# A change to a kernel

A Trainium2 kernel in Tile. Each change is traced through the code before it is run; then its result is given, and at the end why.

## The kernel

This version passes the check below. Parts that the changes do not touch are left out, as marked.

~~~python
import math
from contextlib import ExitStack
import concourse.bass as bass
import concourse.tile as tile
from concourse import mybir
from concourse.masks import make_identity
from concourse._compat import with_exitstack
F32 = mybir.dt.float32
F32R = mybir.dt.float32r
AF = mybir.ActivationFunctionType
ALU = mybir.AluOpType
AX = mybir.AxisListType
PSUM = bass.MemoryType.PSUM
B, N, D, P = 2, 1024, 256, 128
NT = N // P
H, HD = 16, 16
FF = 4 * D
R = 8
HALF = N // 2
_VEC = [("bm", 12), ("bc", 4), ("dd", 2), ("b01", 8), ("b02", 2),
        ("n1", 2), ("f1b", 4), ("qb", 2), ("kb", 2), ("vb", 2), ("pb", 2), ("n2", 2), ("f2b", 4), ("b11", 8),
        ("l2g", 2), ("l2b", 2), ("b21", 2),
        ("l3g", 2), ("l3b", 2), ("bg", 2), ("bb", 2), ("bq", 4), ("t", 4)]
_VOFF = {}
# ... lines 25 to 28 left out
NVEC = _o
@with_exitstack
def kernel_body(
# ... lines 32 to 53 left out
    wgb: bass.AP,
    wqkv: bass.AP,
    wp3: bass.AP,
    out: bass.AP,
    upto: int = 3,
):
    nc = tc.nc
    V, S, G, T = nc.vector, nc.scalar, nc.gpsimd, nc.tensor
    cp = ctx.enter_context(tc.tile_pool(name="const", bufs=1))
    ps = ctx.enter_context(tc.tile_pool(name="ps", bufs=1, space=PSUM))
    sm = ctx.enter_context(tc.tile_pool(name="small", bufs=4))
    cnt = [0]
    def uid(s):
        cnt[0] += 1
        return f"{s}_{cnt[0]}"
    rp = ctx.enter_context(tc.tile_pool(name="ring", bufs=2))
    def big(dt, name):
        return rp.tile([P, 1024], dt, tag="big", name=uid(name), bufs=10)
    def psA():
        return ps.tile([P, 1024], F32, tag="A", name=uid("psA"), bufs=2)
    def psB():
        return ps.tile([P, 512], F32, tag="B", name=uid("psB"), bufs=3)
    def psC():
        return ps.tile([P, 512], F32, tag="C", name=uid("psC"), bufs=1)
    def flat(ap):
        return ap.rearrange("p a b -> p (a b)")
    def bc_mid(ap, n):
        return ap.unsqueeze(1).to_broadcast([ap.shape[0], n, ap.shape[1]])
    def bc_last(ap, n):
        return ap.unsqueeze(len(ap.shape)).to_broadcast(list(ap.shape) + [n])
    ident = cp.tile([P, P], F32, name="ident")
    make_identity(nc, ident)
    xt = []
    xv = [x[b].rearrange("(t p) d -> p t d", p=P) for b in range(B)]
    for b in range(B):
        xt.append(cp.tile([P, NT, D], F32, name=f"x{b}"))
    nc.sync.dma_start(xt[0][:, 0:4, :], xv[0][:, 0:4, :])
    vt = cp.tile([P, NVEC], F32, name="vt")
    nc.scalar.dma_start(vt, vec)
    nc.sync.dma_start(xt[0][:, 4:8, :], xv[0][:, 4:8, :])
    def vc(n):
        o, c = _VOFF[n]
        return vt[:, o : o + c]
    tT = vc("t").rearrange("p (c b) -> p c b", c=2)
    nhalf = cp.tile([P, 8], F32, name="nhalf")
    V.memset(nhalf, -0.5)
    onesm = cp.tile([P, P], F32, name="onesm")
    V.memset(onesm, 1.0)
    def rstd_of(var, eps, scale=1.0):
        n = var.shape[-1]
        a = sm.tile([P, n], F32, tag=f"rs{n}", name=uid("rs"))
        V.tensor_scalar(a, var, scale, eps, ALU.mult, ALU.add)
        r = sm.tile([P, n], F32, tag=f"rp{n}", name=uid("rp"))
        G.tensor_tensor(r, a, nhalf[:, :n], ALU.pow)
        return r
    def cond_mm(dst, w, nchunk, rhs):
        pt = psB()
        nb = rhs.shape[-1]
        for o in range(nchunk):
            for k in range(2):
                T.matmul(pt[:, o * nb : (o + 1) * nb], w[:, k, o * P : (o + 1) * P], rhs[:, k, :], start=k == 0, stop=k == 1)
        return pt[:, : nchunk * nb].rearrange("p (o b) -> p o b", b=nb)
    def cond_vec(name, w, nchunk, bias, rhs=None):
        pt = cond_mm(None, w, nchunk, tT if rhs is None else rhs)
        nb = pt.shape[-1]
        d = cp.tile([P, nchunk, nb], F32, name=name)
        V.tensor_tensor(d, pt, bc_last(bias, nb), ALU.add)
        return d
    def vmul(name, a, b):
        d = cp.tile(list(a.shape), F32, name=name)
        V.tensor_tensor(d, a, b, ALU.mult)
        return d
    def vop(name, a, b, op):
        d = cp.tile(list(a.shape), F32, name=name)
        V.tensor_tensor(d, a, b, op)
        return d
    def plus1(name, a):
        d = cp.tile(list(a.shape), F32, name=name)
        V.tensor_scalar(d, a, 1.0, None, ALU.add)
        return d
    def bcast_rows(dst, v):
        nb = v.shape[-1]
        for b in range(nb):
            pt = psB()
            for c in range(2):
                e = sm.tile([P, P], F32, tag="bce", bufs=1, name=uid("bce"))
# ... lines 140 to 142 left out
    def layer_norm(pool, xb, nt=4):
        st = sm.tile([P, nt, 6], F32, tag="bst", name=uid("bst"))
        mv = sm.tile([P, nt, 2], F32, tag="bmv", name=uid("bmv"))
        for t in range(nt):
            V.bn_stats(st[:, t, :], xb[:, t, :])
            V.bn_aggr(mv[:, t, :], st[:, t, :])
        r = rstd_of(mv[:, :, 1], 1e-5)
        xn = pool.tile([P, nt, D], F32, tag="xn", name=uid("xn"))
        for t in range(nt):
            V.tensor_scalar(xn[:, t, :], xb[:, t, :], mv[:, t, 0:1], r[:, t : t + 1], ALU.subtract, ALU.mult)
        return xn
    def rms_norm(pool, xb, nt=4):
        ss = sm.tile([P, nt], F32, tag="rms", name=uid("rms"))
        xn = pool.tile([P, nt, D], F32, tag="xn", name=uid("xn"))
# ... lines 157 to 161 left out
        return xn
    def to_feat(xn, c):
        pt = psB()
        for t in range(4):
            T.transpose(pt[:, t * P : (t + 1) * P], xn[:, t, c * P : (c + 1) * P], ident)
        return pt
    def split(hi, lo, v, eh=None, el=None):
        (eh or V).tensor_copy(hi, v)
        (el or V).tensor_tensor(lo, v, hi.bitcast(F32), ALU.subtract)
    def feat_split(pool, xn, a, sh):
        hl = pool.tile([P, 2, 2, 512], F32R, tag="act", name=uid("act"))
        for c in range(2):
            pt = to_feat(xn, c)
            v = pool.tile([P, 512], F32, tag="v", bufs=3, name=uid("v"))
            S.activation(v, pt, AF.Identity, bias=sh[:, c : c + 1], scale=a[:, c : c + 1])
            split(hl[:, c, 0, :], hl[:, c, 1, :], v)
        return hl
    def mm3(o, terms):
        n = len(terms) * 3
        i = 0
        for lh, ll, rh, rl in terms:
            for l, r in ((lh, rh), (lh, rl), (ll, rh)):
                T.matmul(o, l, r, start=i == 0, stop=i == n - 1)
                i += 1
    wq_t = cp.tile([P, 2, 1536], F32R, name="wq_t")
    rowst = cp.tile([P, 3, D], F32, name="rowst")
    gB = cp.tile([P, 2, D], F32, name="gB")
    bB = cp.tile([P, 2, D], F32, name="bB")
    wp3_t = cp.tile([P, 2, 512], F32R, name="wp3_t")
    blocks = [(b, h) for b in range(B) for h in range(2)]
    def xblk(b, h):
        return xt[b][:, 4 * h : 4 * h + 4, :]
    def weave(main, side, every=1, per=1):
        i = 0
        for _ in main:
            i += 1
            if i % every == 0:
                for _ in range(per):
                    next(side, None)
    def drain(g):
        for _ in g:
            pass
    def chain(*gs):
        for g in gs:
            yield from g
    def ffn(preps, w1, w2, b1, gelu, finish):
        hl = {0: preps(0)}
        hs = {}
        def U(i, f):
            pt = psB()
            fs = slice(f * P, (f + 1) * P)
            mm3(pt, [(w1[0][:, k, fs], w1[1][:, k, fs], hl[i][:, k, 0, :], hl[i][:, k, 1, :]) for k in range(2)])
            g = rp.tile([P, 512], F32, tag="v", bufs=3, name=uid("g"))
            S.activation(g, pt, gelu, bias=b1[:, f : f + 1])
            ht = big(F32R, "h").rearrange("p (i n) -> p i n", i=2)
            split(ht[:, 0, :], ht[:, 1, :], g)
            hs[i, f] = ht
        def Vt(i, po, t, f):
            ts = slice(t * P, (t + 1) * P)
            h = hs[i, f]
            for n, (l, r) in enumerate(((0, 0), (0, 1), (1, 0))):
                T.matmul(po[:, t, :], h[:, l, ts], w2[r][:, f, :], start=f == 0 and n == 0, stop=f == 7 and n == 2)
        U(0, 0)
        U(0, 1)
        for i in range(4):
            po = psA().rearrange("p (t d) -> p t d", t=4)
            for f in range(2, 8):
                U(i, f)
                for t in (0, 2):
                    Vt(i, po, t, f - 2)
                if f == 3 and i < 3:
                    hl[i + 1] = preps(i + 1)
                yield
            for t in (0, 2):
                Vt(i, po, t, 6)
            if i < 3:
                U(i + 1, 0)
                yield
                U(i + 1, 1)
            for t in (0, 2):
                Vt(i, po, t, 7)
            yield
            for t in (1, 3):
                for f in range(8):
                    Vt(i, po, t, f)
                yield
            finish(i, po)
    sL3 = ExitStack()
    wpA = sL3.enter_context(tc.tile_pool(name="wA", bufs=1, reuse_waits="tile"))
    w1_t = wpA.tile([P, 2, 2048], F32R, tag="w1", name="w1_0")
    w2_t = wpA.tile([P, 2, 2048], F32R, tag="w2", name="w2_0")
    pL1 = wpA.tile([P, 1, D], F32, name="pL1")
    rGF = wpA.tile([P, B, D], F32, name="rGF")
    rGFB = wpA.tile([P, B, D], F32, name="rGFB")
    w4 = [wpA.tile([R, 4, D], F32, name=f"w4_{b}") for b in range(B)]
    a12 = wpA.tile([P, 2, 2, 2, R], F32, name="a12")
    def stage(name):
        return wpA.tile([P, 1024], F32, tag="stage", name=uid(name), bufs=3)
    def split_gen(dst, src, n):
        for j in range(0, n, 1024):
            e = min(j + 1024, n)
            st = stage("ws")
            nc.sync.dma_start(st[:, : e - j], src[:, j:e])
            h = dst[:, 0, j:e]
            S.copy(h, st[:, : e - j])
            G.tensor_tensor(dst[:, 1, j:e], st[:, : e - j], h.bitcast(F32), ALU.subtract)
            yield
    def wview(t, k):
        return [t[:, i, :].rearrange("p (k n) -> p k n", k=k) for i in range(2)]
    def wstage(src, name, n=512):
        st = stage(name)[:, : 2 * n].rearrange("p (k n) -> p k n", k=2)
        nc.sync.dma_start(st, src)
        return st
    sL0 = ExitStack()
    p0 = sL0.enter_context(tc.tile_pool(name="L0", bufs=1, reuse_waits="tile"))
    s5t = cp.tile([P, 3], F32, name="s5t")
    nc.scalar.dma_start(s5t, s5v)
    wms = [wstage(wm[:, :, i * 512 : (i + 1) * 512], "wm") for i in range(3)]
    sb = p0.tile([P, 2, D], F32, name="sb")
    nc.scalar.dma_start(sb, s5b)
    sc = p0.tile([P, 2, D], F32, name="sc")
# ... lines 283 to 290 left out
    def c1(n, w=1):
        return cp.tile([P, w], F32, name=n)
# ... lines 293 to 295 left out
    S.activation(rr, lre, AF.Exp, scale=dt_)
# ... lines 297 to 300 left out
    MAGIC = 12582912.0
# ... lines 302 to 312 left out
    S.activation(csk, q1, AF.Sin, scale=0.5)
# ... lines 314 to 335 left out
    bb_ = p0.tile([P, 2, D], F32, name="bbar")
# ... lines 337 to 340 left out
    bT = p0.tile([P, 2, 2, P], F32, name="bT")
    pt = psB()
# ... lines 343 to 347 left out
        xb = xblk(b, h)
        xn = layer_norm(rp, xb)
# ... lines 350 to 354 left out
    ct = p0.tile([P, N], F32, name="ct")
    sn = p0.tile([P, N], F32, name="sn")
# ... lines 357 to 359 left out
    tr1 = rp.tile([P, 512], F32, tag="v", bufs=3, name="tr1")
    tr2 = rp.tile([P, 512], F32, tag="v", bufs=3, name="tr2")
    for k in range(10):
        n = 2 ** k
        ck, sk = csk[:, k : k + 1], snk[:, k : k + 1]
# ... lines 365 to 373 left out
    rG, rGD, rGS = (p0.tile([P, B, D], F32, name=n) for n in ("rG", "rGD", "rGS"))
# ... lines 375 to 378 left out
    for b in range(B):
        w = p0.tile([P, 2, D], F32, name=f"wab{b}")
# ... lines 381 to 391 left out
    def s5b(b, h, ux):
        u, xn = ux
        xb = xblk(b, h)
        hs = slice(h * HALF, (h + 1) * HALF)
# ... lines 396 to 408 left out
        if h == 0:
            zprev[b] = cp.tile([P, 1], F32, name=f"zl{b}")
# ... lines 411 to 416 left out
        xb = xblk(b, h)
        po = psA().rearrange("p (t d) -> p t d", t=4)
# ... lines 419 to 438 left out
    L = {}
    def prep_l1():
        wf = wstage(wf1, "wf1")
        fl1 = cond_vec("fl1", wf, 4, vc("f1b"))
        L["a1"] = vmul("a1", plus1("fl1p", fl1[:, 0:2, :]), bc_last(vc("n1"), 2))
        L["s1"] = fl1[:, 2:4, :]
        yield
        yield from split_gen(wq_t[:, :, 0:1024], wqk, 1024)
        wv_ = wstage(wvt, "wv", D)
        wp_ = wstage(wpj, "wp", D)
        wvp = wq_t[:, :, 1024:1536].rearrange("p i (k n) -> p i k n", k=2)
        for m in range(2):
            pt = psB()
            for k in range(2):
                T.matmul(pt[:, :D], wv_[:, k, m * P : (m + 1) * P], wp_[:, k, :], start=k == 0, stop=k == 1)
            S.copy(wvp[:, 0, m, :], pt[:, :D])
            V.tensor_tensor(wvp[:, 1, m, :], pt[:, :D], wvp[:, 0, m, :].bitcast(F32), ALU.subtract)
            yield
        pbv = cond_vec("pbv", wp_, 2, vc("pb"), vc("vb").unsqueeze(2))
        bcast_rows(pL1, pbv)
        yield
        wf = wstage(wf2, "wf2")
        fl2 = cond_vec("fl2", wf, 4, vc("f2b"))
        L["a2"] = vmul("a2", plus1("fl2p", fl2[:, 0:2, :]), bc_last(vc("n2"), 2))
        L["s2"] = fl2[:, 2:4, :]
        yield
    def prep_l3():
        wgs = wstage(wgb, "wg")
        gam = cond_vec("gam", wgs[:, :, 0:D], 2, vc("bg"))
        bet = cond_vec("bet", wgs[:, :, D : 2 * D], 2, vc("bb"))
        yield
        L["a3"] = vmul("a3", gam, bc_last(vc("l3g"), 2))
        s3 = vmul("s3a", gam, bc_last(vc("l3b"), 2))
        L["s3"] = vop("s3", s3, bet, ALU.add)
        bcast_rows(gB, L["a3"])
        yield
        bcast_rows(bB, L["s3"])
        yield
        yield from split_gen(wp3_t, wp3, 512)
    def prep_l2():
        w21s = wstage(w21, "w21", D)
        def colsum(v):
            pt = psB()
            for k in range(2):
                T.matmul(pt[:, 0:2], onesm, v[:, k, :], start=k == 0, stop=k == 1)
            return pt[:, 0:2].unsqueeze(1).to_broadcast([P, 2, 2])
        cen = cp.tile([P, 2, 2], F32, name="cen")
        V.scalar_tensor_tensor(cen, colsum(tT), -1.0 / D, tT, ALU.mult, ALU.add)
        csq = vmul("csq", cen, cen)
        cvar = cp.tile([P, 2, 2], F32, name="cvar")
        V.tensor_scalar(cvar, colsum(csq), 1.0 / D, 1e-5, ALU.mult, ALU.add)
        crs = cp.tile([P, 2, 2], F32, name="crs")
        G.tensor_tensor(crs, cvar, nhalf[:, 0:4].rearrange("p (a b) -> p a b", a=2), ALU.pow)
        yield
        V.tensor_tensor(cen, cen, crs, ALU.mult)
        V.tensor_tensor(cen, cen, bc_last(vc("l2g"), 2), ALU.mult)
        V.tensor_tensor(cen, cen, bc_last(vc("l2b"), 2), ALU.add)
        hpre = cond_vec("hpre", w21s, 2, vc("b21"), cen)
        hT = cp.tile([P, 2, 32], F32, name="hT")
        V.memset(hT, 0.0)
        S.activation(hT[:, :, 0:2], hpre, AF.Gelu)
        yield
        for b in range(B):
            nc.scalar.dma_start(w4[b], b22)
        for rd in range(4):
            sts = []
            for g in range(4):
                sts.append(wstage(w22[4 * rd + g], "w22"))
            pt = psB()
            for g in range(4):
                for k in range(2):
                    T.matmul(pt[32 * g : 32 * g + 32, :], hT[:, k, :], sts[g][:, k, :], start=k == 0, stop=k == 1)
            wrow = rp.tile([P, 512], F32, tag="v", bufs=3, name=uid("wrow"))
            V.tensor_copy(wrow, pt)
            for b in range(B):
                wr = rp.tile([R, D], F32, tag="wr", bufs=1, name=uid("wr"))
                for r in range(R):
                    src = 32 * (r // 2) + b
                    nc.sync.dma_start(wr[r : r + 1, :], wrow[src : src + 1, (r % 2) * D : (r % 2 + 1) * D])
                V.tensor_tensor(w4[b][:, rd, :], w4[b][:, rd, :], wr, ALU.add)
            yield
        pt = psB()
        for b in range(B):
            for i in range(2):
                for c in range(2):
                    o = ((b * 2 + i) * 2 + c) * R
                    T.transpose(pt[:, o : o + R], w4[b][:, 2 * i, c * P : (c + 1) * P], ident[:R, :R])
        V.tensor_copy(a12.rearrange("p b i c r -> p (b i c r)"), pt[:, : 8 * R])
        yield
    def prep_ff0(i):
        b, h = blocks[i]
        xb = xblk(b, h)
        xn = layer_norm(rp, xb)
        hl = feat_split(rp, xn, af[:, :, b], bf[:, :, b])
        G.tensor_tensor(xb, xb, bc_mid(rGFB[:, b, :], 4), ALU.add)
        return hl
    def fin_ff0(i, po):
        b, h = blocks[i]
        xb = xblk(b, h)
        tmp = big(F32, "tmp").rearrange("p (t d) -> p t d", t=4)
        V.tensor_tensor(tmp, po, bc_mid(rGF[:, b, :], 4), ALU.mult)
        V.tensor_tensor(xb, tmp, xb, ALU.add)
    side = chain(prep_l1(), prep_l3(), prep_l2())
    weave(ffn(prep_ff0, wview(w1_t, 2), wview(w2_t, 8), vc("b01"), AF.Gelu_apprx_tanh, fin_ff0), side)
    drain(side)
    if upto == 0:
        for b in range(B):
            nc.sync.dma_start(out[b].rearrange("(t p) d -> p t d", p=P), xt[b])
        sL3.close()
        return
    sL1 = ExitStack()
    p1 = sL1.enter_context(tc.tile_pool(name="L1", bufs=1, reuse_waits="tile"))
    wqk_v = wview(wq_t[:, :, 0:1024], 2)
    wvp = wq_t[:, :, 1024:1536].rearrange("p i (k n) -> p i k n", k=2)
    def l1_norm(b, h):
        xb = xblk(b, h)
        xn = rms_norm(rp, xb)
        hl = feat_split(rp, xn, L["a1"][:, :, b], L["s1"][:, :, b])
        G.tensor_tensor(xb, xb, bc_mid(pL1[:, 0, :], 4), ALU.add)
        return hl
    def l1_qkv(hls):
        qk = {}
        vv = p1.tile([P, 2, NT, D], F32R, tag="vv", name=uid("vv"))
        for f in (2, 3, 0, 1):
            for h in range(2):
                pt = psB()
                fs = slice(f * P, (f + 1) * P)
                hl = hls[h]
                mm3(pt, [(wqk_v[0][:, k, fs], wqk_v[1][:, k, fs], hl[:, k, 0, :], hl[:, k, 1, :]) for k in range(2)])
                bias = (vc("qb") if f < 2 else vc("kb"))[:, f % 2 : f % 2 + 1]
                o = big(F32R, "qk").rearrange("p (i n) -> p i n", i=2)
                S.activation(o[:, 0, :], pt, AF.Identity, bias=bias)
                V.scalar_tensor_tensor(o[:, 1, :], pt, bias, o[:, 0, :].bitcast(F32), ALU.add, ALU.subtract)
                qk[f, h] = o
        for h in range(2):
            hl = hls[h]
            for t2 in range(2):
                pt = psB()
                for j in range(2):
                    t = 2 * t2 + j
                    ts = slice(t * P, (t + 1) * P)
                    mm3(pt[:, j * D : (j + 1) * D], [(hl[:, k, 0, ts], hl[:, k, 1, ts], wvp[:, 0, k, :], wvp[:, 1, k, :]) for k in range(2)])
                t0_ = 4 * h + 2 * t2
                hi = flat(vv[:, 0, t0_ : t0_ + 2, :])
                S.copy(hi, pt)
                V.tensor_tensor(flat(vv[:, 1, t0_ : t0_ + 2, :]), pt, hi.bitcast(F32), ALU.subtract)
        return qk, vv
    def l1_scores(q, qk):
        pa = psA()
        h, t = q // 4, q % 4
        ts = slice(t * P, (t + 1) * P)
        for n in range(2):
            mm3(pa[:, n * 512 : (n + 1) * 512], [(qk[k, h][:, 0, ts], qk[k, h][:, 1, ts], qk[2 + k, n][:, 0, :], qk[2 + k, n][:, 1, :]) for k in range(2)])
        m = sm.tile([P, 1], F32, tag="m", name=uid("m"))
        V.tensor_reduce(m, pa, AX.X, ALU.max)
        nm = sm.tile([P, 1], F32, tag="nm", name=uid("nm"))
        V.tensor_scalar(nm, m, -0.0625, None, ALU.mult)
        pe = big(F32, "pe")
        rs = sm.tile([P, 1], F32, tag="rsum", name=uid("rsum"))
        S.activation(pe, pa, AF.Exp, bias=nm, scale=0.0625, accum_out=rs)
        ri = sm.tile([P, 1], F32, tag="ri", name=uid("ri"))
        V.reciprocal(ri, rs)
        return pe, ri
    def l1_tr(pe):
        pT = p1.tile([P, 2, 1024], F32R, tag="pT", name=uid("pT"), bufs=2)
# ... lines 604 to 612 left out
    def l1_av(b, q, pT, ri, vv):
        po = psC()[:, :D]
        mm3(po, [(pT[:, 0, c * P : (c + 1) * P], pT[:, 1, c * P : (c + 1) * P], vv[:, 0, c, :], vv[:, 1, c, :]) for c in range(NT)])
        V.scalar_tensor_tensor(xt[b][:, q, :], po, ri, xt[b][:, q, :], ALU.mult, ALU.add)
    def l1_attn(b, hls, qkvs):
        qk, vv = qkvs
        sc_, tr_ = {}, {}
        for q in range(NT + 2):
            if q < NT:
                sc_[q] = l1_scores(q, qk)
            if q >= 2:
                pT, ri = tr_.pop(q - 2)
                l1_av(b, q - 2, pT, ri, vv)
            if 1 <= q <= NT:
                pe, ri = sc_.pop(q - 1)
                tr_[q - 1] = (l1_tr(pe), ri)
            if b == 0 and q in (3, 5):
                hls.append(l1_norm(1, (q - 3) // 2))
            yield
    w1n = wpA.tile([P, 2, 2048], F32R, tag="w1", name="w1_1")
    w2n = wpA.tile([P, 2, 2048], F32R, tag="w2", name="w2_1")
    hls = [l1_norm(0, 0), l1_norm(0, 1)]
    qkvs = l1_qkv(hls)
    hls = []
    side = chain(split_gen(w1n, w11, 2048), split_gen(w2n, w12, 2048))
    weave(l1_attn(0, hls, qkvs), side)
    qkvs = l1_qkv(hls)
    weave(l1_attn(1, None, qkvs), side)
    drain(side)
    sL1.close()
    def prep_ff1(i):
        b, h = blocks[i]
        xb = xblk(b, h)
        xn = rms_norm(rp, xb)
        hl = feat_split(rp, xn, L["a2"][:, :, b], L["s2"][:, :, b])
        G.tensor_tensor(xb, xb, bc_mid(rowst[:, 0, :], 4), ALU.add)
        return hl
    def fin_ff1(i, po):
        xb = xblk(*blocks[i])
        V.tensor_tensor(xb, po, xb, ALU.add)
    drain(ffn(prep_ff1, wview(w1n, 2), wview(w2n, 8), vc("b11"), AF.Gelu, fin_ff1))
    if upto == 1:
        for b in range(B):
            nc.sync.dma_start(out[b].rearrange("(t p) d -> p t d", p=P), xt[b])
        sL3.close()
        return
    def l2_low(b, src, i):
        pt = psB()
        for c in range(2):
            T.matmul(pt[:R, :], a12[:, b, i, c, :], src[:, c, :], start=c == 0, stop=c == 1)
        y = rp.tile([P, 512], F32, tag="v", bufs=3, name=uid("y"))[:R, :]
        V.tensor_copy(y, pt[:R, :])
        return y
    def l2_batch(b):
        st = {}
        for h in range(2):
            xT = big(F32, "xT").rearrange("p (c n) -> p c n", c=2)
            for c in range(2):
                pt = to_feat(xblk(b, h), c)
                S.copy(xT[:, c, :], pt)
            st[h] = xT
            yield
        for h in range(2):
            st[h] = l2_low(b, st[h], 0)
            yield
        for h in range(2):
            y1 = st[h]
            y2 = big(F32, "y2").rearrange("p (c n) -> p c n", c=2)
            for c in range(2):
                pt = psB()
                T.matmul(pt, w4[b][:, 1, c * P : (c + 1) * P], y1, start=True, stop=True)
                S.activation(y2[:, c, :], pt, AF.Gelu)
            st[h] = y2
            yield
        for h in range(2):
            st[h] = l2_low(b, st[h], 1)
            yield
        for h in range(2):
            xb = xblk(b, h)
            y3 = st[h]
            for t2 in range(2):
                po = psB()
                for j in range(2):
                    t = 2 * t2 + j
                    T.matmul(po[:, j * D : (j + 1) * D], y3[:, t * P : (t + 1) * P], w4[b][:, 3, :], start=True, stop=True)
                xs = flat(xb[:, 2 * t2 : 2 * t2 + 2, :])
                V.tensor_tensor(xs, po, xs, ALU.add)
            yield
    drain(split_gen(wq_t, wqkv, 1536))
    for b in range(B):
        drain(l2_batch(b))
    if upto == 2:
        for b in range(B):
            nc.sync.dma_start(out[b].rearrange("(t p) d -> p t d", p=P), xt[b])
        sL3.close()
        return
    sL3.close()
    p3 = ctx.enter_context(tc.tile_pool(name="L3", bufs=1, reuse_waits="tile"))
    wqkv_v = wview(wq_t, 2)
    wp3_v = wview(wp3_t, 2)
    def new_stacks(tag):
        t = [p3.tile([P, N], F32R, tag=f"{tag}{i}", name=uid(tag)) for i in range(8)]
        return t
    def l3_norm(b, h):
        xn = layer_norm(rp, xblk(b, h))
        return feat_split(rp, xn, L["a3"][:, :, b], L["s3"][:, :, b])
    def l3_qk(hls, f, st):
        tag = "qs" if f < 2 else "ks"
        for i in range(4):
            pr = (f % 2) * 4 + i
            st[tag, pr] = p3.tile([P, N], F32R, tag=f"{tag}{pr}", name=uid(tag))
            for j in range(2):
                nc.sync.dma_start(st[tag, pr][64 * j + 48 : 64 * j + 64, :].bitcast(F32).rearrange("o (t q) -> o t q", q=64), bc_mid((onesm[0:16, 0:64] if f >= 2 else ident[64:80, 0:64]), 16))
        slots = ((0, 0), (16, 1), (32, 0)) if f < 2 else ((0, 0), (16, 0), (32, 1))
        for h in range(2):
            hl = hls[h]
            hs = slice(h * HALF, (h + 1) * HALF)
            pt = psB()
            fs = slice(f * P, (f + 1) * P)
            mm3(pt, [(wqkv_v[0][:, k, fs], wqkv_v[1][:, k, fs], hl[:, k, 0, :], hl[:, k, 1, :]) for k in range(2)])
            t2 = big(F32R, "qt").rearrange("p (i n) -> p i n", i=2)
            bias = vc("bq")[:, f : f + 1]
            S.activation(t2[:, 0, :], pt, AF.Identity, bias=bias)
            V.scalar_tensor_tensor(t2[:, 1, :], pt, bias, t2[:, 0, :].bitcast(F32), ALU.add, ALU.subtract)
            for hd in range(8):
                d = st[tag, (f % 2) * 4 + hd // 2]
                base = 64 * (hd % 2)
                for off, i in slots:
                    nc.sync.dma_start(d[base + off : base + off + 16, hs].bitcast(F32), t2[16 * hd : 16 * hd + 16, i, :].bitcast(F32))
            yield
    def l3_v(hls, st):
        for g in range(4):
            v = p3.tile([P, NT, 4, 32], F32, tag="v3", name=uid("v3"), bufs=5)
            G.memset(v[:, :, :, 16:32].rearrange("p t h d -> p (t h) d"), 0.0)
            G.memset(v[:, :, :, 16:17].rearrange("p t h d -> p (t h) d"), 16.0)
            st["v", g] = v
        for h in range(2):
            hl = hls[h]
            for t2 in range(2):
                pt = psB()
                for j in range(2):
                    ts = slice((2 * t2 + j) * P, (2 * t2 + j + 1) * P)
                    mm3(pt[:, j * D : (j + 1) * D], [(hl[:, k, 0, ts], hl[:, k, 1, ts], wqkv_v[0][:, k, 512:768], wqkv_v[1][:, k, 512:768]) for k in range(2)])
                for g in range(4):
                    V.tensor_tensor(
                        st["v", g][:, 4 * h + 2 * t2 : 4 * h + 2 * t2 + 2, :, 0:16],
                        pt.rearrange("p (t g h d) -> p t g h d", t=2, g=4, d=16)[:, :, g, :, :],
                        bc_mid(rowst[:, 2, 64 * g : 64 * g + 64], 2).rearrange("p t (h d) -> p t h d", d=16),
                        ALU.add,
                    )
                yield
    def l3_max(st, g):
        for pp in range(2):
            pr = 2 * g + pp
            qs, ks = st["qs", pr], st["ks", pr]
            mx = sm.tile([P, 2, NT, 2], F32, tag="mx", name=uid("mx"))
            for t in range(NT):
                for n in range(2):
                    for j in range(2):
                        r = slice(64 * j, 64 * j + 64)
                        pt = psB()
                        T.matmul(pt, qs[r, t * P : (t + 1) * P], ks[r, n * 512 : (n + 1) * 512], start=True, stop=True)
                        V.tensor_reduce(mx[:, j, t, n : n + 1], pt, AX.X, ALU.max)
                if t < NT - 1:
                    yield
            m1 = sm.tile([P, 16], F32, tag="m1", name=uid("m1"))
            V.tensor_reduce(m1, mx.rearrange("p j t n -> p (j t) n"), AX.X, ALU.max)
            pt = psB()
            T.transpose(pt[:16, :P], m1, ident)
            mt = sm.tile([16, 2, P], F32R, tag="mt", bufs=2, name=uid("mt"))
            S.activation(mt[:, 0, :], pt[:16, :P], AF.Copy, scale=-1.0)
            V.scalar_tensor_tensor(mt[:, 1, :], pt[:16, :P], -1.0, mt[:, 0, :].bitcast(F32), ALU.mult, ALU.subtract)
            for j in range(2):
                for i in range(2):
                    nc.sync.dma_start(qs[64 * j + 48 + i : 64 * j + 49 + i, :].rearrange("o (t q) -> o t q", t=NT).bitcast(F32), mt[8 * j : 8 * j + 8, i, :].bitcast(F32))
            yield
    def l3_av(b, st, g, hf, ot):
        acc = psC()
        hs = slice(hf * HALF, (hf + 1) * HALF)
        def scores(c):
            pes = []
            for pp in range(2):
                pr = 2 * g + pp
                pa = psA()
                for j in range(2):
                    r = slice(64 * j, 64 * j + 64)
                    T.matmul(pa[:, j * 512 : (j + 1) * 512], st["ks", pr][r, c * P : (c + 1) * P], st["qs", pr][r, hs], start=True, stop=True)
                pe = big(F32, "pe")
                S.activation(pe, pa, AF.Exp)
                pes.append(pe)
            return pes
        def av(c, pes):
            for i in range(4):
                T.matmul(acc[32 * i : 32 * i + 32, :], st["v", g][:, c, i, :], pes[i // 2][:, (i % 2) * 512 : (i % 2 + 1) * 512], start=c == 0, stop=c == NT - 1, tile_position=(0, 32 * i))
        prev = None
        for c in range(NT):
            pes = scores(c)
            if prev is not None:
                av(c - 1, prev)
            prev = pes
            yield
        av(NT - 1, prev)
        ev = rp.tile([P, 512], F32, tag="v", bufs=3, name=uid("ev"))
        S.copy(ev, acc)
        pt = psB()
        for t in range(4):
            T.transpose(pt[:, t * P : (t + 1) * P], ev[:, t * P : (t + 1) * P], ident)
        p4 = pt.rearrange("p (t h d) -> p t h d", t=4, h=4)
        rc = sm.tile([P, 4, 4, 1], F32, tag="rc", name=uid("rc"))
        V.reciprocal(rc, p4[:, :, :, 16:17])
        V.tensor_tensor(
            ot[:, :, 64 * g : 64 * g + 64].rearrange("p t (h d) -> p t h d", h=4),
            p4[:, :, :, 0:16],
            rc.to_broadcast([P, 4, 4, 16]),
            ALU.mult,
        )
    def l3_out(b, hf, ot):
        xb = xblk(b, hf)
        hl = rp.tile([P, 2, 2, 512], F32R, tag="act", name=uid("act"))
        for c in range(2):
            pt = to_feat(ot, c)
            S.copy(hl[:, c, 0, :], pt)
            V.tensor_tensor(hl[:, c, 1, :], pt, hl[:, c, 0, :].bitcast(F32), ALU.subtract)
        yield
        for t2 in range(2):
            po = psB()
            for j in range(2):
                ts = slice((2 * t2 + j) * P, (2 * t2 + j + 1) * P)
                mm3(po[:, j * D : (j + 1) * D], [(hl[:, k, 0, ts], hl[:, k, 1, ts], wp3_v[0][:, k, :], wp3_v[1][:, k, :]) for k in range(2)])
            xs = xb[:, 2 * t2 : 2 * t2 + 2, :]
            V.tensor_tensor(flat(xs), po, flat(xs), ALU.add)
            xn = layer_norm(rp, xs, 2)
            G.tensor_tensor(xs, xs, bc_mid(bB[:, b, :], 2), ALU.add)
            G.tensor_tensor(xn, xn, bc_mid(gB[:, b, :], 2), ALU.mult)
            G.tensor_tensor(xn, xn, xs, ALU.add)
            o = out[b].rearrange("(t p) d -> p t d", p=P)
            nc.sync.dma_start(o[:, 4 * hf + 2 * t2 : 4 * hf + 2 * t2 + 2, :], xn)
            yield
    sts = [{}, {}]
    def l3_pre(b):
        hls = []
        for h in range(2):
            hls.append(l3_norm(b, h))
            xb = xblk(b, h)
            G.tensor_tensor(xb, xb, bc_mid(rowst[:, 1, :], 4), ALU.add)
            yield
        for f in (2, 0):
            yield from l3_qk(hls, f, sts[b])
        if b == 0:
            yield from l3_v(hls, sts[b])
        sts[b]["hls"] = hls
    def l3_pre2(b):
        hls = sts[b]["hls"]
        if b == 1:
            yield from l3_v(hls, sts[b])
        for f in (3, 1):
            yield from l3_qk(hls, f, sts[b])
    def l3_attn(b, ots):
        for g in range(4):
            for hf in range(2):
                yield from l3_av(b, sts[b], g, hf, ots[hf])
    drain(l3_pre(0))
    drain(l3_max(sts[0], 0))
    pend_out = iter(())
    for b in range(B):
        ots = [big(F32, "ot").rearrange("p (t d) -> p t d", t=4) for _ in range(2)]
        for g in range(4):
            sides = []
            if g == 0:
                sides = [l3_pre2(b), l3_max(sts[b], 1)]
            elif g == 1:
                sides = [pend_out, l3_max(sts[b], 2)]
            elif g == 2:
                sides = [l3_max(sts[b], 3)] + ([l3_pre(1)] if b == 0 else [])
            elif b == 0:
                sides = [l3_max(sts[1], 0)]
            side = chain(*sides)
            main = chain(l3_av(b, sts[b], g, 0, ots[0]), l3_av(b, sts[b], g, 1, ots[1]))
            weave(main, side, 1, 2 if g in (0, 2) else 1)
            drain(side)
        pend_out = chain(l3_out(b, 0, ots[0]), l3_out(b, 1, ots[1]))
    drain(pend_out)
_ORDER = ["x", "vec", "rows", "wm", "wc", "s5v", "s5b", "s5c", "w01", "w02", "wf1", "wqk", "wvt", "wpj", "wf2",
          "w11", "w12", "w21", "w22", "b22", "wgb", "wqkv", "wp3"]
def layout(inputs):
    import numpy as np
    i = {k: np.asarray(v) for k, v in inputs.items()}
    def kt(w):
        k = w.shape[0] // P
        return w.reshape(k, P, w.shape[1]).transpose(1, 0, 2)
    def fl(w):
        return kt(w).reshape(P, -1)
    def col(v):
        return v.reshape(-1, P).T
    L0, L1, L2, L3 = "L0_cond_", "L1_cond_", "L2_cond_", "L3_cond_"
    perm = np.arange(3 * D).reshape(H, HD, 3).transpose(2, 0, 1).reshape(-1)
    wq3 = i[L3 + "Wqkv"][perm]
    bq3 = i[L3 + "bqkv"][perm]
    vs = {
        "bm": i[L0 + "bm"], "bc": i[L0 + "bc"], "dd": i[L0 + "D_diag"], "b01": i[L0 + "b1"], "b02": i[L0 + "b2"],
        "n1": i[L1 + "norm1_w"], "f1b": i[L1 + "film1_b"], "qb": i[L1 + "q_b"], "kb": i[L1 + "k_b"],
        "vb": i[L1 + "v_b"], "pb": i[L1 + "proj_b"], "n2": i[L1 + "norm2_w"], "f2b": i[L1 + "film2_b"],
        "b11": i[L1 + "mlp_b1"], "l2g": i[L2 + "ln_g"], "l2b": i[L2 + "ln_b"], "b21": i[L2 + "b1"],
        "l3g": i[L3 + "ln_g"], "l3b": i[L3 + "ln_b"], "bg": i[L3 + "bg"], "bb": i[L3 + "bb"], "bq": bq3[: 2 * D],
        "t": i["cond_1024"].reshape(B, 2, P).transpose(1, 0, 2).reshape(-1),
    }
    w22 = i[L2 + "W2"].reshape(D, 4, D, R).transpose(0, 1, 3, 2).reshape(2, P, 16, 512).transpose(2, 1, 0, 3)
    dup = lambda v: np.concatenate([v, v])
    d = {
        "x": i["x"],
        "vec": np.concatenate([col(vs[n]) for n, _ in _VEC], axis=1),
        "rows": np.stack([i[L1 + "mlp_b2"], i[L3 + "bp"], bq3[2 * D :]]),
        "wm": kt(i[L0 + "Wm"]),
        "wc": kt(i[L0 + "Wc"]),
        "s5v": np.stack([dup(i[L0 + n]) for n in ("Lam_re", "Lam_im", "log_step")], axis=1),
        "s5b": np.stack([np.concatenate([i[L0 + "B_re"], i[L0 + "B_im"]]), np.concatenate([i[L0 + "B_im"], i[L0 + "B_re"]])], axis=1),
        "s5c": np.stack([np.concatenate([i[L0 + "C_re"].T, i[L0 + "C_im"].T]), np.concatenate([i[L0 + "C_im"].T, i[L0 + "C_re"].T])], axis=1),
        "w01": fl(i[L0 + "W1"]),
        "w02": fl(i[L0 + "W2"]),
        "wf1": kt(i[L1 + "film1_w"]),
        "wqk": fl(np.concatenate([i[L1 + "q_w"], i[L1 + "k_w"]], axis=1)),
        "wvt": kt(i[L1 + "v_w"].T),
        "wpj": kt(i[L1 + "proj_w"]),
        "wf2": kt(i[L1 + "film2_w"]),
        "w11": fl(i[L1 + "mlp_w1"]),
        "w12": fl(i[L1 + "mlp_w2"]),
        "w21": kt(i[L2 + "W1"]),
        "w22": w22,
        "b22": i[L2 + "b2"].reshape(4, D, R).transpose(2, 0, 1),
        "wgb": kt(np.concatenate([i[L3 + "Wg"].T, i[L3 + "Wb"].T], axis=1)),
        "wqkv": fl(wq3.T),
        "wp3": fl(i[L3 + "Wp"].T),
    }
    return {k: np.ascontiguousarray(v) for k, v in d.items()}
def kernel(**inputs):
# ... lines 948 to 952 left out
    for name in _ORDER:
        a = laid[name]
        arrays[f"in_{name}_dram"] = a
        args.append(nc.dram_tensor(f"in_{name}_dram", a.shape, mybir.dt.from_np(a.dtype), kind="ExternalInput").ap())
    args.append(nc.dram_tensor("out_0_dram", (B, N, D), F32, kind="ExternalOutput").ap())
# ... lines 958 to 962 left out
~~~

## The check

Each version is built for the chip and then run in the instruction-level simulator with its race detector on. The run must end, and the outputs must be finite and agree with the reference within bounds. A version can fail by a data race, a semaphore race, a deadlock, NaN or inf, wrong values, a read of memory that it has not written, or a refusal by the build. The simulator fills memory that was never written with NaN and refuses most reads of bytes that still belong to an earlier tile. Tile gives a tile its slot at its first write; tiles of one tag take their slots in the order in which the code first writes them, while other ready work may be reordered; a deadlock over slots is found when the kernel is built.

## Change 1, to the kernel above

~~~diff
--- before.py
+++ after.py
@@ -68,7 +68,7 @@
         return f"{s}_{cnt[0]}"
     rp = ctx.enter_context(tc.tile_pool(name="ring", bufs=2))
     def big(dt, name):
-        return rp.tile([P, 1024], dt, tag="big", name=uid(name), bufs=10)
+        return rp.tile([P, 1024], dt, tag="big", name=uid(name), bufs=9)
     def psA():
         return ps.tile([P, 1024], F32, tag="A", name=uid("psA"), bufs=2)
     def psB():
@@ -191,13 +191,17 @@
     blocks = [(b, h) for b in range(B) for h in range(2)]
     def xblk(b, h):
         return xt[b][:, 4 * h : 4 * h + 4, :]
-    def weave(main, side, every=1, per=1):
-        i = 0
-        for _ in main:
-            i += 1
-            if i % every == 0:
-                for _ in range(per):
-                    next(side, None)
+    def weave(main, side, nm, ns):
+        done = 0
+        for i, _ in enumerate(main):
+            while done < (i + 1) * ns // nm:
+                next(side, None)
+                done += 1
+    def merge(jobs):
+        order = sorted((((k + 0.5) / n, i) for i, (_, n) in enumerate(jobs) for k in range(n)))
+        for _, i in order:
+            next(jobs[i][0], None)
+            yield
     def drain(g):
         for _ in g:
             pass
@@ -539,7 +543,7 @@
         V.tensor_tensor(tmp, po, bc_mid(rGF[:, b, :], 4), ALU.mult)
         V.tensor_tensor(xb, tmp, xb, ALU.add)
     side = chain(prep_l1(), prep_l3(), prep_l2())
-    weave(ffn(prep_ff0, wview(w1_t, 2), wview(w2_t, 8), vc("b01"), AF.Gelu_apprx_tanh, fin_ff0), side)
+    weave(ffn(prep_ff0, wview(w1_t, 2), wview(w2_t, 8), vc("b01"), AF.Gelu_apprx_tanh, fin_ff0), side, 39, 39)
     drain(side)
     if upto == 0:
         for b in range(B):
@@ -635,9 +639,10 @@
     qkvs = l1_qkv(hls)
     hls = []
     side = chain(split_gen(w1n, w11, 2048), split_gen(w2n, w12, 2048))
-    weave(l1_attn(0, hls, qkvs), side)
+    weave(l1_attn(0, hls, qkvs), side, 10, 4)
     qkvs = l1_qkv(hls)
-    weave(l1_attn(1, None, qkvs), side)
+    side = split_gen(wq_t, wqkv, 1536)
+    weave(l1_attn(1, None, qkvs), side, 10, 2)
     drain(side)
     sL1.close()
     def prep_ff1(i):
@@ -650,12 +655,6 @@
     def fin_ff1(i, po):
         xb = xblk(*blocks[i])
         V.tensor_tensor(xb, po, xb, ALU.add)
-    drain(ffn(prep_ff1, wview(w1n, 2), wview(w2n, 8), vc("b11"), AF.Gelu, fin_ff1))
-    if upto == 1:
-        for b in range(B):
-            nc.sync.dma_start(out[b].rearrange("(t p) d -> p t d", p=P), xt[b])
-        sL3.close()
-        return
     def l2_low(b, src, i):
         pt = psB()
         for c in range(2):
@@ -698,56 +697,63 @@
                 xs = flat(xb[:, 2 * t2 : 2 * t2 + 2, :])
                 V.tensor_tensor(xs, po, xs, ALU.add)
             yield
-    drain(split_gen(wq_t, wqkv, 1536))
-    for b in range(B):
-        drain(l2_batch(b))
-    if upto == 2:
-        for b in range(B):
-            nc.sync.dma_start(out[b].rearrange("(t p) d -> p t d", p=P), xt[b])
-        sL3.close()
-        return
-    sL3.close()
-    p3 = ctx.enter_context(tc.tile_pool(name="L3", bufs=1, reuse_waits="tile"))
+    def take(g, n):
+        for _ in range(n):
+            if next(g, StopIteration) is StopIteration:
+                return
+            yield
     wqkv_v = wview(wq_t, 2)
     wp3_v = wview(wp3_t, 2)
-    def new_stacks(tag):
-        t = [p3.tile([P, N], F32R, tag=f"{tag}{i}", name=uid(tag)) for i in range(8)]
-        return t
-    def l3_norm(b, h):
-        xn = layer_norm(rp, xblk(b, h))
-        return feat_split(rp, xn, L["a3"][:, :, b], L["s3"][:, :, b])
-    def l3_qk(hls, f, st):
-        tag = "qs" if f < 2 else "ks"
-        for i in range(4):
-            pr = (f % 2) * 4 + i
-            st[tag, pr] = p3.tile([P, N], F32R, tag=f"{tag}{pr}", name=uid(tag))
+    st3 = {}
+    def l3_init():
+        for s in range(3):
+            st3["q", s] = p3.tile([P, 2, 2, N], F32R, name=f"qz{s}")
+            st3["k", s] = p3.tile([P, 2, N], F32R, name=f"ks{s}")
+            qf = st3["q", s].bitcast(F32)
+            G.memset(qf[64:128, :, 0, :], 0.0)
+            G.memset(qf[0:64, :, 1, :], 0.0)
             for j in range(2):
-                nc.sync.dma_start(st[tag, pr][64 * j + 48 : 64 * j + 64, :].bitcast(F32).rearrange("o (t q) -> o t q", q=64), bc_mid((onesm[0:16, 0:64] if f >= 2 else ident[64:80, 0:64]), 16))
-        slots = ((0, 0), (16, 1), (32, 0)) if f < 2 else ((0, 0), (16, 0), (32, 1))
+                G.memset(qf[64 * j + 32 : 64 * j + 64, :, j, :], 0.0)
+                G.memset(st3["k", s].bitcast(F32)[64 * j + 32 : 64 * j + 64, :, :], 1.0)
+            yield
+    def l3_norm(b):
+        st3["hl", b] = []
         for h in range(2):
-            hl = hls[h]
+            xb = xblk(b, h)
+            xn = layer_norm(rp, xb)
+            st3["hl", b].append(feat_split(rp, xn, L["a3"][:, :, b], L["s3"][:, :, b]))
+            G.tensor_tensor(xb, xb, bc_mid(rowst[:, 1, :], 4), ALU.add)
+            yield
+    def l3_proj(gg):
+        b, g = gg // 4, gg % 4
+        hi, lo = big(F32R, "qh"), big(F32R, "ql")
+        bias = vc("bq")[:, g : g + 1]
+        fs = slice(g * P, (g + 1) * P)
+        for h in range(2):
+            hl = st3["hl", b][h]
             hs = slice(h * HALF, (h + 1) * HALF)
             pt = psB()
-            fs = slice(f * P, (f + 1) * P)
             mm3(pt, [(wqkv_v[0][:, k, fs], wqkv_v[1][:, k, fs], hl[:, k, 0, :], hl[:, k, 1, :]) for k in range(2)])
-            t2 = big(F32R, "qt").rearrange("p (i n) -> p i n", i=2)
-            bias = vc("bq")[:, f : f + 1]
-            S.activation(t2[:, 0, :], pt, AF.Identity, bias=bias)
-            V.scalar_tensor_tensor(t2[:, 1, :], pt, bias, t2[:, 0, :].bitcast(F32), ALU.add, ALU.subtract)
-            for hd in range(8):
-                d = st[tag, (f % 2) * 4 + hd // 2]
-                base = 64 * (hd % 2)
-                for off, i in slots:
-                    nc.sync.dma_start(d[base + off : base + off + 16, hs].bitcast(F32), t2[16 * hd : 16 * hd + 16, i, :].bitcast(F32))
-            yield
-    def l3_v(hls, st):
+            S.activation(hi[:, hs], pt, AF.Identity, bias=bias)
+            V.scalar_tensor_tensor(lo[:, hs], pt, bias, hi[:, hs].bitcast(F32), ALU.add, ALU.subtract)
+            if h == 0:
+                yield
+        qz, ks = st3["q", gg % 3], st3["k", gg % 3]
+        for hd in range(4):
+            p, j = hd // 2, hd % 2
+            for off, sq, sk in ((0, hi, hi), (16, lo, hi), (32, hi, lo)):
+                r = slice(64 * j + off, 64 * j + off + 16)
+                nc.sync.dma_start(ks[r, p, :].bitcast(F32), sk[64 + 16 * hd : 80 + 16 * hd, :].bitcast(F32))
+                nc.sync.dma_start(qz[r, p, j, :].bitcast(F32), sq[16 * hd : 16 * hd + 16, :].bitcast(F32))
+        yield
+    def l3_v(b):
         for g in range(4):
             v = p3.tile([P, NT, 4, 32], F32, tag="v3", name=uid("v3"), bufs=5)
             G.memset(v[:, :, :, 16:32].rearrange("p t h d -> p (t h) d"), 0.0)
             G.memset(v[:, :, :, 16:17].rearrange("p t h d -> p (t h) d"), 16.0)
-            st["v", g] = v
+            st3["v", 4 * b + g] = v
         for h in range(2):
-            hl = hls[h]
+            hl = st3["hl", b][h]
             for t2 in range(2):
                 pt = psB()
                 for j in range(2):
@@ -755,23 +761,22 @@
                     mm3(pt[:, j * D : (j + 1) * D], [(hl[:, k, 0, ts], hl[:, k, 1, ts], wqkv_v[0][:, k, 512:768], wqkv_v[1][:, k, 512:768]) for k in range(2)])
                 for g in range(4):
                     V.tensor_tensor(
-                        st["v", g][:, 4 * h + 2 * t2 : 4 * h + 2 * t2 + 2, :, 0:16],
+                        st3["v", 4 * b + g][:, 4 * h + 2 * t2 : 4 * h + 2 * t2 + 2, :, 0:16],
                         pt.rearrange("p (t g h d) -> p t g h d", t=2, g=4, d=16)[:, :, g, :, :],
                         bc_mid(rowst[:, 2, 64 * g : 64 * g + 64], 2).rearrange("p t (h d) -> p t h d", d=16),
                         ALU.add,
                     )
                 yield
-    def l3_max(st, g):
-        for pp in range(2):
-            pr = 2 * g + pp
-            qs, ks = st["qs", pr], st["ks", pr]
+    def l3_max(gg):
+        qz, ks = st3["q", gg % 3], st3["k", gg % 3]
+        for p in range(2):
             mx = sm.tile([P, 2, NT, 2], F32, tag="mx", name=uid("mx"))
             for t in range(NT):
                 for n in range(2):
                     for j in range(2):
-                        r = slice(64 * j, 64 * j + 64)
+                        r = slice(64 * j, 64 * j + 48)
                         pt = psB()
-                        T.matmul(pt, qs[r, t * P : (t + 1) * P], ks[r, n * 512 : (n + 1) * 512], start=True, stop=True)
+                        T.matmul(pt, qz[r, p, j, t * P : (t + 1) * P], ks[r, p, n * 512 : (n + 1) * 512], start=True, stop=True)
                         V.tensor_reduce(mx[:, j, t, n : n + 1], pt, AX.X, ALU.max)
                 if t < NT - 1:
                     yield
@@ -784,26 +789,27 @@
             V.scalar_tensor_tensor(mt[:, 1, :], pt[:16, :P], -1.0, mt[:, 0, :].bitcast(F32), ALU.mult, ALU.subtract)
             for j in range(2):
                 for i in range(2):
-                    nc.sync.dma_start(qs[64 * j + 48 + i : 64 * j + 49 + i, :].rearrange("o (t q) -> o t q", t=NT).bitcast(F32), mt[8 * j : 8 * j + 8, i, :].bitcast(F32))
-            yield
-    def l3_av(b, st, g, hf, ot):
+                    r = 64 * j + 48 + i
+                    nc.sync.dma_start(qz[r : r + 1, p, j, :].rearrange("o (t q) -> o t q", t=NT).bitcast(F32), mt[8 * j : 8 * j + 8, i, :].bitcast(F32))
+            yield
+    def l3_av(gg, hf):
+        b, g = gg // 4, gg % 4
         acc = psC()
         hs = slice(hf * HALF, (hf + 1) * HALF)
+        qz, ks, v3 = st3["q", gg % 3], st3["k", gg % 3], st3["v", gg]
         def scores(c):
             pes = []
-            for pp in range(2):
-                pr = 2 * g + pp
+            for p in range(2):
                 pa = psA()
                 for j in range(2):
-                    r = slice(64 * j, 64 * j + 64)
-                    T.matmul(pa[:, j * 512 : (j + 1) * 512], st["ks", pr][r, c * P : (c + 1) * P], st["qs", pr][r, hs], start=True, stop=True)
+                    T.matmul(pa[:, j * 512 : (j + 1) * 512], ks[:, p, c * P : (c + 1) * P], qz[:, p, j, hs], start=True, stop=True)
                 pe = big(F32, "pe")
                 S.activation(pe, pa, AF.Exp)
                 pes.append(pe)
             return pes
         def av(c, pes):
             for i in range(4):
-                T.matmul(acc[32 * i : 32 * i + 32, :], st["v", g][:, c, i, :], pes[i // 2][:, (i % 2) * 512 : (i % 2 + 1) * 512], start=c == 0, stop=c == NT - 1, tile_position=(0, 32 * i))
+                T.matmul(acc[32 * i : 32 * i + 32, :], v3[:, c, i, :], pes[i // 2][:, (i % 2) * 512 : (i % 2 + 1) * 512], start=c == 0, stop=c == NT - 1, tile_position=(0, 32 * i))
         prev = None
         for c in range(NT):
             pes = scores(c)
@@ -820,78 +826,79 @@
         p4 = pt.rearrange("p (t h d) -> p t h d", t=4, h=4)
         rc = sm.tile([P, 4, 4, 1], F32, tag="rc", name=uid("rc"))
         V.reciprocal(rc, p4[:, :, :, 16:17])
+        if g == 0:
+            ots[b, hf] = big(F32, "ot").rearrange("p (t d) -> p t d", t=4)
         V.tensor_tensor(
-            ot[:, :, 64 * g : 64 * g + 64].rearrange("p t (h d) -> p t h d", h=4),
+            ots[b, hf][:, :, 64 * g : 64 * g + 64].rearrange("p t (h d) -> p t h d", h=4),
             p4[:, :, :, 0:16],
             rc.to_broadcast([P, 4, 4, 16]),
             ALU.mult,
         )
-    def l3_out(b, hf, ot):
+    def l3_out(b, hf):
         xb = xblk(b, hf)
-        hl = rp.tile([P, 2, 2, 512], F32R, tag="act", name=uid("act"))
+        hl = [big(F32R, "oh").rearrange("p (i n) -> p i n", i=2) for _ in range(2)]
         for c in range(2):
-            pt = to_feat(ot, c)
-            S.copy(hl[:, c, 0, :], pt)
-            V.tensor_tensor(hl[:, c, 1, :], pt, hl[:, c, 0, :].bitcast(F32), ALU.subtract)
+            pt = to_feat(ots.pop((b, hf)) if c else ots[b, hf], c)
+            S.copy(hl[c][:, 0, :], pt)
+            V.tensor_tensor(hl[c][:, 1, :], pt, hl[c][:, 0, :].bitcast(F32), ALU.subtract)
         yield
         for t2 in range(2):
             po = psB()
             for j in range(2):
                 ts = slice((2 * t2 + j) * P, (2 * t2 + j + 1) * P)
-                mm3(po[:, j * D : (j + 1) * D], [(hl[:, k, 0, ts], hl[:, k, 1, ts], wp3_v[0][:, k, :], wp3_v[1][:, k, :]) for k in range(2)])
+                mm3(po[:, j * D : (j + 1) * D], [(hl[k][:, 0, ts], hl[k][:, 1, ts], wp3_v[0][:, k, :], wp3_v[1][:, k, :]) for k in range(2)])
             xs = xb[:, 2 * t2 : 2 * t2 + 2, :]
             V.tensor_tensor(flat(xs), po, flat(xs), ALU.add)
             xn = layer_norm(rp, xs, 2)
             G.tensor_tensor(xs, xs, bc_mid(bB[:, b, :], 2), ALU.add)
-            G.tensor_tensor(xn, xn, bc_mid(gB[:, b, :], 2), ALU.mult)
-            G.tensor_tensor(xn, xn, xs, ALU.add)
+            e = G if b == 0 else V
+            e.tensor_tensor(xn, xn, bc_mid(gB[:, b, :], 2), ALU.mult)
+            e.tensor_tensor(xn, xn, xs, ALU.add)
             o = out[b].rearrange("(t p) d -> p t d", p=P)
             nc.sync.dma_start(o[:, 4 * hf + 2 * t2 : 4 * hf + 2 * t2 + 2, :], xn)
             yield
-    sts = [{}, {}]
-    def l3_pre(b):
-        hls = []
-        for h in range(2):
-            hls.append(l3_norm(b, h))
-            xb = xblk(b, h)
-            G.tensor_tensor(xb, xb, bc_mid(rowst[:, 1, :], 4), ALU.add)
-            yield
-        for f in (2, 0):
-            yield from l3_qk(hls, f, sts[b])
-        if b == 0:
-            yield from l3_v(hls, sts[b])
-        sts[b]["hls"] = hls
-    def l3_pre2(b):
-        hls = sts[b]["hls"]
-        if b == 1:
-            yield from l3_v(hls, sts[b])
-        for f in (3, 1):
-            yield from l3_qk(hls, f, sts[b])
-    def l3_attn(b, ots):
-        for g in range(4):
-            for hf in range(2):
-                yield from l3_av(b, sts[b], g, hf, ots[hf])
-    drain(l3_pre(0))
-    drain(l3_max(sts[0], 0))
-    pend_out = iter(())
-    for b in range(B):
-        ots = [big(F32, "ot").rearrange("p (t d) -> p t d", t=4) for _ in range(2)]
-        for g in range(4):
-            sides = []
-            if g == 0:
-                sides = [l3_pre2(b), l3_max(sts[b], 1)]
-            elif g == 1:
-                sides = [pend_out, l3_max(sts[b], 2)]
-            elif g == 2:
-                sides = [l3_max(sts[b], 3)] + ([l3_pre(1)] if b == 0 else [])
-            elif b == 0:
-                sides = [l3_max(sts[1], 0)]
-            side = chain(*sides)
-            main = chain(l3_av(b, sts[b], g, 0, ots[0]), l3_av(b, sts[b], g, 1, ots[1]))
-            weave(main, side, 1, 2 if g in (0, 2) else 1)
-            drain(side)
-        pend_out = chain(l3_out(b, 0, ots[0]), l3_out(b, 1, ots[1]))
-    drain(pend_out)
+    ff1 = ffn(prep_ff1, wview(w1n, 2), wview(w2n, 8), vc("b11"), AF.Gelu, fin_ff1)
+    drain(take(ff1, 20))
+    weave(ff1, l2_batch(0), 19, 10)
+    drain(l2_batch(1))
+    if upto == 2:
+        for b in range(B):
+            nc.sync.dma_start(out[b].rearrange("(t p) d -> p t d", p=P), xt[b])
+        sL3.close()
+        return
+    sL3.close()
+    p3 = ctx.enter_context(tc.tile_pool(name="L3", bufs=1, reuse_waits="tile"))
+    drain(l3_init())
+    drain(l3_norm(0))
+    drain(l3_proj(0))
+    drain(l3_v(0))
+    drain(l3_proj(1))
+    drain(l3_max(0))
+    ots = {}
+    for gg in range(8):
+        b, g = gg // 4, gg % 4
+        jobs = []
+        if gg < 7:
+            jobs.append((l3_max(gg + 1), 16))
+        other = []
+        if gg == 4:
+            other += [(l3_out(0, 0), 3), (l3_out(0, 1), 3)]
+        if gg < 6:
+            other.append((l3_proj(gg + 2), 2))
+        if gg == 1:
+            other.append((l3_norm(1), 2))
+        if gg == 3:
+            other.append((l3_v(1), 4))
+        if other:
+            jobs.append((chain(*[o for o, _ in other]), sum(n for _, n in other)))
+        n = sum(n for _, n in jobs)
+        side = merge(jobs)
+        weave(chain(l3_av(gg, 0), l3_av(gg, 1)), side, 16, n)
+        drain(side)
+        for j, _ in jobs:
+            drain(j)
+    drain(l3_out(1, 0))
+    drain(l3_out(1, 1))
 _ORDER = ["x", "vec", "rows", "wm", "wc", "s5v", "s5b", "s5c", "w01", "w02", "wf1", "wqk", "wvt", "wpj", "wf2",
           "w11", "w12", "w21", "w22", "b22", "wgb", "wqkv", "wp3"]
 def layout(inputs):
@@ -906,6 +913,7 @@
         return v.reshape(-1, P).T
     L0, L1, L2, L3 = "L0_cond_", "L1_cond_", "L2_cond_", "L3_cond_"
     perm = np.arange(3 * D).reshape(H, HD, 3).transpose(2, 0, 1).reshape(-1)
+    perm = np.concatenate([perm[: 2 * D].reshape(2, 4, 64).transpose(1, 0, 2).reshape(-1), perm[2 * D :]])
     wq3 = i[L3 + "Wqkv"][perm]
     bq3 = i[L3 + "bqkv"][perm]
     vs = {
~~~

### Trace

1. Hunks in order.
- `big`: tag "big", `bufs` 10 to 9, 4096 B a slot.
- `weave(main, side, nm, ns)` and new `merge`: order of emission only.
- ff0 weave 39/39; l1 weaves 10/4 and 10/2. The load of `wqkv` into `wq_t` moves under `l1_attn(1)`.
- ff1 is now cut by `take(ff1, 20)` and woven with `l2_batch(0)` at 19/10.
- `l3_init`: three `qz` tiles `[P,2,2,N]` and three `ks` tiles `[P,2,N]`, memset once. `l3_proj`, `l3_max`, `l3_av` rotate on `gg % 3`.
- `l3_out` takes two big tiles instead of an "act" tile; `ots` is allocated late; VectorE does the last ops for b == 1.
- `layout`: `perm` regroups q and k by groups of 64.

2. Yield counts. `ffn` yields 6+1+1+2 = 10 for i<3 and 9 for i=3, so 39. `l1_attn` yields 10. `split_gen` yields 2 for 2048 and 2 for 1536 (j=0, 1024). With 10/4, the fourth `next` comes at i=9 and executes the second chunk of `w2n`, so replacing `side` loses no load. The second side is drained.

3. Does the early write of `wq_t` overtake `l1_qkv`? `side = split_gen(wq_t, wqkv, 1536)` comes after `qkvs = l1_qkv(hls)` for b=1, the last reader of `wqk_v` and `wvp`. Same tile, so the framework orders the write behind the reads. `stage` lives in `wpA`, still open.

4. ff1 cut at 20. The 20th yield precedes `finish(1, po)`. Is block 1 unfinished when `l2_batch(0)` reads it? The weave's first `next(main)` executes `finish(1)`, and at i=0 the side quota is 1*10//19 = 0. The side begins at i=1 (20//19 = 1). Blocks 0 and 1 are complete. At i=18 the quota is 10, all ten yields of `l2_batch`. The iterator is then exhausted, which executes `finish(3)` before `l2_batch(1)`.

5. Nine big slots in `ffn`. Tiles h(i,0..7) live until the t=1,3 matmuls; h(i+1,0) is the ninth, h(i+1,1) the tenth. Its first write must wait for h(i,0), whose last reader `Vt(i, po, 3, 0)` is emitted later. Is that a cycle? Those `Vt` read h(i,*) and `po`, none of which depend on h(i+1,1). U(i+1,1) only keeps one psB tile until its activation and one "v" tile until its split. The matmuls progress and free the slot. It is a stall, not a cycle.

6. Nine slots in `l1_attn`. `qk` holds 8. At `l1_scores(q)` pe_{q-1} is live, so pe_q is the tenth. Its release comes from `l1_tr(pe)` for q-1, emitted later, which takes pe_{q-1} and its own `pT` and needs nothing of pe_q. The lines of `l1_tr` are partly left out. If its evacuation uses ScalarE it must pass the waiting Exp; ready work may be reordered, so this resolves too.

7. ff1 woven with l2, block i=2. Order: h20..h23, xT0, h24, h25, xT1, h26, h27 (tenth). xT0 is freed by `l2_low` right after; it needs one psB tile. Then h30, h31 wait for xT1 or h20; tag "v" (3) holds y0, g30, g31 and y1 waits. PE: pt30, pt31, pt_y1 need no more than psB's three banks, and `Vt` for t=1,3 use the already held `po`. They free h20 onward, h30/h31 are split, g's go, y1 is written. For block 3: y2_0 is freed before h36, giving h30..h37 plus y2_1 = 9. No cycle.

8. Big tiles in L3. pe 4, `qh`/`ql` 2, `ots` 2: 8. At gg=4, "other" runs at (k+0.5)/8: out(0,0) at .06 to .31, out(0,1) at .44 to .69, proj at .81 and .94. First: ots 2 + pe 4 + oh 2 = 8. ots[1,0] appears near .5, when ots[0,1] is already transposed: 1+2+4 = 7. It stays inside 9.

9. Rotation. In gg: av reads gg%3, max(gg+1) reads and writes (gg+1)%3, proj(gg+2) writes (gg-1)%3, whose av is emitted earlier. Values gg=0: 0,1,2; gg=3: 0,1,2; gg=5: 2,0,1 and proj(7). gg=7: `merge([])`, quota 0. Each slot projected in the loop is projected in the round before its max.

10. Contents. `qz[:, :, j]`: the other half zero, rows 64j+32..63 zero, then DMA fills 64j+0..47 with hi, lo, hi; rows 48, 49 get -max hi and lo. `ks`: hi, hi, lo, and ones in 48..63. With K=128 the product is hi·hi + lo·hi + hi·lo - max, and the other head's rows meet zeros. On reuse, rows 48, 49 still hold an old maximum; `r = slice(64 * j, 64 * j + 48)` in `l3_max` excludes them, and they are rewritten before `l3_av`. Every byte of both tiles is written before first read.

11. Legality. Memsets start at 0, 32, 64, 96, with 64 partitions from 0/64 and 32 from 32/96. Matmul operands start at 0 or 64, output 512 fp32 in one bank. The memsets write F32 through `bitcast(F32)` into tiles read as F32R; 0.0 and 1.0 are exact. Whether the builder objects to such a producer is not shown; the Trainium skill does not say.

12. `perm[:512].reshape(2,4,64).transpose(1,0,2)` makes columns g*128..+63 the q of group g and +64..127 its k. `sk[64 + 16 * hd ...]`, `sq[16 * hd ...]` and column g of "bq" match. V columns from 512 are unchanged.

13. Tag "act" (2): `l3_norm(1)` in gg=1 is chained after proj(3), the last reader of b=0's pair. Tag "v3" (5): `l3_v(1)` in gg=3 needs 4 slots while only tile 3 is live. Yields: max 16, out 3, norm 2, proj 2, v 4, all equal to the listed counts.

14. Space, bytes per partition. L3: 3*(16384+8192)+5*4096 = 94208 (before: 65536+20480 = 86016). Ring: 36864+6144+8192+16384+1024 = 68608. Const, large tiles: 512+16384+320+32+512+12288+3072+4096+4096 = 41312. Const, printed small tiles: about 900. Small pool: about 5250. Sum about 210280. The Trainium skill's SBUF page gives about 208 KiB usable, 212992. About 2.7 KB remain for the left-out small const tiles, mostly ones of 32 B. It fits closely; the hidden lines prevent an exact total.

15. `l3_out`: `ots.pop` occurs at c=1, after c=0 read the same tile. VectorE's inputs `xn`, `gB`, `xs` all start at partition 0, so the quadrant hazard on the VectorE page does not arise.

16. Weighing: no printed line gives a race, stale read or wrong value. The riskiest access is the Exp into pe_q with all nine big slots held; the later, independent transposes of pe_{q-1} close it. Remaining doubts are space, slot waits with nine buffers, and the F32 memset feeding F32R. The forecast is a pass.

Verdict before the run: it passes the check (chance of passing: 75 in 100).

### Result

The version passed the check.

## Why change 1 passed

A near version deadlocked:

~~~text
DeadlockException: Deadlock detected!
Tile v3_1435_6922 (needed by I-6923, InstMemset from kernel.py::747) is waiting for a slot of tag 'v3' of pool 'L3' (bufs=5); all of that tag's slots are held by v3_1433_6916, v3_1434_6919, v3_755_4575, v3_756_4578, v3_757_4581.
Tile act_998_5450 (needed by I-5458, InstTensorCopy from kernel.py::169) is waiting for a slot of tag 'act' of pool 'ring' (bufs=2); all of that tag's slots are held by act_735_4469, act_745_4508.
Tile v_1016_5518 (needed by I-5519, InstActivation from kernel.py::176) is waiting for a slot of tag 'v' of pool 'ring' (bufs=3); all of that tag's slots are held by v_1000_5456, v_1002_5465, v_1014_5509.
[cut]
~~~

From that version to this one (the hunks that bear on the fault; 4 others are left out):

~~~diff
--- before.py
+++ after.py
@@ -871,27 +878,26 @@
     for gg in range(8):
         b, g = gg // 4, gg % 4
-        if g == 0:
-            ots[b] = [big(F32, "ot").rearrange("p (t d) -> p t d", t=4) for _ in range(2)]
-        sides, n = [], 0
+        jobs = []
         if gg < 7:
-            sides.append(l3_max(gg + 1))
-            n += 16
+            jobs.append((l3_max(gg + 1), 16))
+        other = []
+        if gg == 4:
+            other += [(l3_out(0, 0), 3), (l3_out(0, 1), 3)]
+        if gg < 6:
+            other.append((l3_proj(gg + 2), 2))
         if gg == 1:
-            sides.insert(0, l3_norm(1))
-            n += 2
+            other.append((l3_norm(1), 2))
         if gg == 3:
-            sides.append(l3_v(1))
-            n += 4
-        if gg < 6:
-            sides.append(l3_proj(gg + 2))
-            n += 2
-        if gg == 6:
-            sides.insert(0, chain(l3_out(0, 0, ots[0][0]), l3_out(0, 1, ots[0][1])))
-            n += 6
-        side = chain(*sides)
-        weave(chain(l3_av(gg, 0, ots[b][0]), l3_av(gg, 1, ots[b][1])), side, 16, n)
+            other.append((l3_v(1), 4))
+        if other:
+            jobs.append((chain(*[o for o, _ in other]), sum(n for _, n in other)))
+        n = sum(n for _, n in jobs)
+        side = merge(jobs)
+        weave(chain(l3_av(gg, 0), l3_av(gg, 1)), side, 16, n)
         drain(side)
-    drain(l3_out(1, 0, ots[1][0]))
-    drain(l3_out(1, 1, ots[1][1]))
+        for j, _ in jobs:
+            drain(j)
+    drain(l3_out(1, 0))
+    drain(l3_out(1, 1))
 _ORDER = ["x", "vec", "rows", "wm", "wc", "s5v", "s5b", "s5c", "w01", "w02", "wf1", "wqk", "wvt", "wpj", "wf2",
           "w11", "w12", "w21", "w22", "b22", "wgb", "wqkv", "wp3"]
~~~

The tightest place is tag "act", `bufs=2`. `l3_norm(0)` fills both slots, and `l3_proj(3)` in round `gg == 1` is the last reader of that pair. This version appends `(l3_proj(gg + 2), 2)` to `other` before `(l3_norm(1), 2)`, and `chain` keeps that order. The last reads are therefore emitted before `l3_norm(1)` asks for a slot.

The near version had `sides.insert(0, l3_norm(1))`, ahead of `l3_max(2)` and `l3_proj(3)`. Its message shows act_998 waiting for a `split` copy while act_735 and act_745, likely batch 0's pair, hold both slots. The "v" tiles waiting to be split then stay held and v_1016 cannot be written. The `ev` tile of a later `l3_av` comes after v_1016 in tag "v", so the psB tile for its transposes cannot be written. Likely `l3_proj(3)`, whose psB tiles come after that one in tag "B", then cannot free "act"; the cut message does not show the tag "B" link.

The v3 line is a consequence: three older tiles, likely groups 1 to 3, are still held, so round 1 never finished. The deciding rule, that tiles of one tag get slots in code order, comes from the checker's statement. In the original kernel, `l3_pre2(0)` in round 0 finished with batch 0's pair before `l3_pre(1)` in round 2.

On a chip. No chip run of this version is shown, and a pass in the simulator leaves that open.

The trace in hindsight. Step 13 decided it: `l3_norm(1)` is "chained after proj(3), the last reader of b=0's pair". That is exactly the order the near version lacked. Recounted: 39 ffn yields, 8 big tiles in round 4, 94208 B for L3 and 68608 B for the ring all hold. Step 6 rested on left-out lines of `l1_tr`, step 14 on unseen small tiles. The pass settles for this check the space, the nine big slots and the F32 memset behind an F32R tile. Step 16 ranked the Exp into a big slot as riskiest, while the near version's run points to "act".

To carry over. When jobs are reordered in a software pipeline, check for each tag whose slots cannot hold the old and the new tiles together that the last reader of the old tiles is emitted before the first write of the new ones, or that it does not wait, directly or through a chain of other tags, for the waiting writer or for anything held up behind it.
